# A change to a kernel

A Trainium2 kernel in Tile for eight cores. Each change is traced through the code before it is run; then its result is given, and at the end why.

## The inputs

From the reference program:

~~~python
kernel_name = 'mk_xattn_ffn_d2_seqx_r4_dc2b4e'
~~~

The reference program's inputs, by name, type and shape, before any split over the cores:

~~~text
x: bfloat16 [8, 256, 256]
ctx_1024: bfloat16 [8, 256, 256]
L0_xattn_Wq: bfloat16 [256, 256]
L0_xattn_bq: bfloat16 [256]
L0_xattn_Wk: bfloat16 [256, 256]
L0_xattn_bk: bfloat16 [256]
L0_xattn_Wv: bfloat16 [256, 256]
L0_xattn_bv: bfloat16 [256]
L0_xattn_Wo: bfloat16 [256, 256]
L0_xattn_bo: bfloat16 [256]
L0_ffn_router_weight: bfloat16 [8, 256]
L0_ffn_w1: bfloat16 [8, 512, 256]
L0_ffn_w2: bfloat16 [8, 256, 256]
L1_xattn_Wq: bfloat16 [256, 256]
L1_xattn_bq: bfloat16 [256]
L1_xattn_Wk: bfloat16 [256, 256]
L1_xattn_bk: bfloat16 [256]
L1_xattn_Wv: bfloat16 [256, 256]
L1_xattn_bv: bfloat16 [256]
L1_ffn_router_w: bfloat16 [8, 256]
L1_ffn_actor_w1: bfloat16 [50, 256]
L1_ffn_actor_b1: bfloat16 [50]
L1_ffn_actor_w2: bfloat16 [6, 50]
L1_ffn_actor_b2: bfloat16 [6]
L1_ffn_gate_w: bfloat16 [8, 672, 256]
L1_ffn_up_w: bfloat16 [8, 672, 256]
L1_ffn_down_w: bfloat16 [8, 256, 672]
~~~

## The kernel

This version passes the check below.

~~~python
import concourse.bass as bass
from concourse import mybir
from concourse.masks import make_identity
BF = mybir.dt.bfloat16
H16 = mybir.dt.float16
F = mybir.dt.float32
A = mybir.ActivationFunctionType
AX = mybir.AxisListType
OP = mybir.AluOpType
EPS = 1e-5
RG = [list(range(8))]
def input_shard_spec():
    b = ("core_a", "core_b", "hbm")
    return {"x": (b, None, None), "ctx_1024": (b, None, None)}
class Plan:
    def __init__(self):
        self.free = {"pe": 0.0, "dve": 0.0, "act": 0.0, "pool": 0.0}
        self.w, self.r, self.bank, self.last = {}, {}, {}, 0.0
    def op(self, eng, dur, outs, srcs):
        t = self.free[eng]
        for k in srcs:
            if k in self.w:
                e, x = self.w[k]
                t = max(t, x + (0.2 if e != eng else 0.0 if eng == "pe" else 0.13))
        for k in outs:
            if k in self.w and self.w[k][0] != eng:
                t = max(t, self.w[k][1] + 0.2)
            for e, x in self.r.get(k, {}).items():
                if e != eng:
                    t = max(t, x + 0.2)
        t += dur
        self.free[eng] = t
        for k in outs:
            self.w[k] = (eng, t)
        for k in srcs:
            self.r.setdefault(k, {})[eng] = t
        self.last = max(self.last, t)
    def done(self, k):
        return max([self.w.get(k, ("", 0.0))[1]] + list(self.r.get(k, {}).values()))
    def sync(self):
        t = max(self.free.values())
        for e in self.free:
            self.free[e] = t
class Eng:
    def __init__(self, plan, real, eng):
        self.plan, self.real, self.eng = plan, real, eng
    def __getattr__(self, m):
        f = getattr(self.real, m)
        if m.startswith("dma") or m == "partition_id":
            return f
        def call(*a, **k):
            res = f(*a, **k)
            aps = [x for x in list(a) + list(k.values()) if hasattr(x, "start_partition") and hasattr(x, "shape")]
            out = k.get("out", a[0] if a else None)
            srcs = [x for x in aps if x is not out]
            def size(x):
                n = 1
                for d in x.shape[1:]:
                    n *= d
                return n
            n = max(size(x) for x in aps)
            e = self.eng
            if e == "pe":
                dur = max(size(out) * PE_COL, 0.02)
            elif e == "act":
                dur = 0.05 + n / 1200
            elif e == "pool":
                dur = 0.03 + n / 1900 if m == "memset" else 0.5 if k.get("op") == OP.pow else 0.2 + n * 0.00165 if m != "tensor_copy" else 0.08 + n / 1000
            else:
                fast = all(x.dtype in (H16, BF) and "PSUM" not in str(x.space).upper() for x in aps)
                dur = 0.065 + n / (1920 if fast else 960)
            self.plan.op(e, dur, [out.name], [x.name for x in srcs])
            return res
        return call
PE_COL = 0.00052
LEAD = 0.3
def kernel(tc, ins, outs):
    nc = tc.nc
    from contextlib import ExitStack
    plan = Plan()
    pe, vec = Eng(plan, nc.tensor, "pe"), Eng(plan, nc.vector, "dve")
    act, pool_ = Eng(plan, nc.scalar, "act"), Eng(plan, nc.gpsimd, "pool")
    with ExitStack() as es:
        cst = es.enter_context(tc.sbuf_pool(name="cst", bufs=1))
        class Stream:
            pass
        S = []
        for t in range(2):
            st = Stream()
            st.t, st.rg, st.bulk = t, None, False
            st.wk = es.enter_context(tc.sbuf_pool(name=f"wk{t}", bufs=1))
            st.wk4 = es.enter_context(tc.sbuf_pool(name=f"wq{t}", bufs=4))
            st.wk8 = es.enter_context(tc.sbuf_pool(name=f"wr{t}", bufs=12))
            st.lg = es.enter_context(tc.psum_pool(name=f"plg{t}", bufs=1))
            S.append(st)
        U = [es.enter_context(tc.psum_pool(name=f"pun{i}", bufs=1)) for i in range(4)]
        tr = es.enter_context(tc.psum_pool(name="ptr", bufs=1))
        pfl = es.enter_context(tc.psum_pool(name="pfl", bufs=1))
        es.enter_context(tc.manual_schedule())
        busy = [None, None]
        used = [0, 0, 0, 0, 0]
        def mine_of(t, own2):
            own = [0, 1] if t == 0 else [2, 3]
            return [0, 1, 2, 3] if busy[1 - t] is None and not own2 else own
        pins = [None, None, None, None]
        later = []
        def lead(s):
            return (0.0 if s.bulk else LEAD) + 0.1 * (s.t == 0)
        def post(t, f, s):
            used[4] += 1
            later.append((t - lead(s), used[4], f))
        def pop():
            x = min(later, key=lambda x: x[:2])
            later.remove(x)
            x[2]()
        def pick(t, own2=False):
            free = [i for i in mine_of(t, own2) if pins[i] is None]
            return min(free, key=lambda j: used[j]) if free else None
        def bank(pool, name, dt=F, own2=False):
            if isinstance(pool, int):
                while pick(pool, own2) is None:
                    pop()
                i = pick(pool, own2)
                used[4] += 1
                used[i] = used[4]
                pins[i] = name
                pool = U[i]
            t = pool.tile([128, 512 if dt == F else 1024], dt, tag="b", name=name)
            k = t[:].name
            old = plan.bank.get(id(pool))
            if old is not None:
                plan.r[k] = {"": plan.done(old)}
            plan.bank[id(pool)] = k
            return t
        def unpin(t):
            k = t[:].name
            for i in range(4):
                if plan.bank.get(id(U[i])) == k:
                    pins[i] = None
        def avail(t, own2=False):
            i = pick(t, own2)
            if i is None:
                return None
            k = plan.bank.get(id(U[i]))
            return plan.done(k) + 0.2 if k is not None else 0.0
        def full(name):
            ap = ins[name]
            return ap[tuple(slice(None) for _ in ap.shape)]
        def fl2(ap):
            return ap.rearrange("p a b -> p (a b)")
        W = {}
        QW, KW, KB = {}, {}, {}
        P0, P1 = "L0_xattn_", "L1_xattn_"
        def mkw(key, eng):
            W[key] = cst.tile([128, 3, 256], BF, name=key)
            if key[-1] in "vo":
                eng.memset(W[key][:, 2, :], 0.0)
        def loadw(key, bias, eng, eng2):
            t = W[key]
            eng.dma_start(out=t[:, 0:2, :], in_=full(key).rearrange("(k p) n -> p k n", p=128))
            eng2.dma_start(out=t[0:1, 2, :], in_=full(bias).unsqueeze(0))
        ident1 = cst.tile([128, 1], H16, name="ident1")
        pool_.memset(ident1[:], 1.0)
        zer = cst.tile([128, 128], H16, name="zer")
        vec.memset(zer[:], 1.0)
        flb = [None]
        def fill(n, cols=128):
            if flb[0] == "off":
                return
            if flb[0] is None:
                flb[0] = bank(pfl, "flb")
            for _ in range(n):
                pe.matmul(flb[0][:, 0:cols], zer[:], zer[:, 0:cols], start=True, stop=True, skip_group_check=True)
        ident = cst.tile([128, 128], H16, name="ident")
        make_identity(nc, ident[:])
        xb = cst.tile([128, 2, 256], BF, name="xb")
        ctxT = cst.tile([128, 2, 256], BF, name="ctxT")
        nc.sync.dma_start_transpose(out=ctxT[:], in_=full("ctx_1024").rearrange("o s h -> (o s) h"))
        nc.scalar.dma_start(out=xb[:], in_=full("x").rearrange("o (t p) h -> p (o t) h", p=128))
        VA = {}
        for l in range(2):
            VA[l] = cst.tile([128, 2, 16, 17], H16, name=f"VA{l}")
            pool_.memset(VA[l][:, :, :, 16:17], 1.0)
        for k in ("Wk", "Wq", "Wv", "Wo"):
            mkw(P0 + k, pool_)
        loadw(P0 + "Wk", P0 + "bk", nc.scalar, pool_)
        loadw(P0 + "Wq", P0 + "bq", nc.scalar, pool_)
        QW[0] = cst.tile([128, 3, 16, 32], BF, name="WqP0")
        pool_.memset(QW[0][:, 0:2, :, 16:32], 0.0)
        pool_.memset(QW[0][:, 2], 0.0)
        loadw(P0 + "Wv", P0 + "bv", nc.sync, pool_)
        loadw(P0 + "Wo", P0 + "bo", nc.sync, pool_)
        ones = cst.tile([128, 256], BF, name="ones")
        mhalf = cst.tile([128, 1], F, name="mhalf")
        vec.memset(mhalf[:], -0.5)
        for l in range(2):
            KW[l] = cst.tile([128, 3, 16, 32], BF, name=f"WkP{l}")
            if l == 1:
                QW[l] = cst.tile([128, 3, 16, 32], BF, name="WqP1")
            KB[l] = cst.tile([128, 4, 4, 256], H16, name=f"KB{l}")
        vec.memset(KW[0][:, 0:2, :, 16:32], 0.0)
        vec.memset(KW[0][:, 2], 0.0)
        vec.memset(ones[:], 1.0)
        vec.memset(KB[0][:].rearrange("p a b c -> p (a b c)"), 0.0)
        w1T, w2T, gT, uT, dT = [], [], [], [], []
        w1f = full("L0_ffn_w1").rearrange("e i h -> (e i) h")
        w2f = full("L0_ffn_w2").rearrange("e h i -> (e h) i")
        gf = full("L1_ffn_gate_w").rearrange("e i h -> (e i) h")
        uf = full("L1_ffn_up_w").rearrange("e i h -> (e i) h")
        df = full("L1_ffn_down_w").rearrange("e h i -> (e h) i")
        def ldT(lst, name, shape, src):
            t = cst.tile(shape, BF, name=f"{name}{len(lst)}")
            nc.sync.dma_start_transpose(out=t[:], in_=src)
            lst.append(t)
        for c in range(4):
            ldT(w1T, "w1T", [128, 2, 1024], w1f[c * 1024:(c + 1) * 1024, :])
            if c % 2 == 0:
                ldT(w2T, "w2T", [128, 2, 1024], w2f[c * 512:c * 512 + 1024, :])
        dn = cst.tile([128, 2, 8, 32], BF, name="dn")
        b1z = cst.tile([128, 56], BF, name="b1z")
        pool_.memset(b1z[:], 0.0)
        for b in range(2):
            nc.sync.dma_start(out=dn[:, b], in_=df[:, 640:672].rearrange("(e b p) i -> b p e i", b=2, p=128)[b])
        nc.sync.dma_start(out=b1z[0:1, 0:50], in_=full("L1_ffn_actor_b1").unsqueeze(0))
        nc.sync.dma_start(out=b1z[0:1, 50:56], in_=full("L1_ffn_actor_b2").unsqueeze(0))
        for c in range(4):
            ldT(gT, "gT", [128, 2, 1344], gf[c * 1344:(c + 1) * 1344, :])
            ldT(uT, "uT", [128, 2, 1344], uf[c * 1344:(c + 1) * 1344, :])
            ldT(dT, "dT", [128, 5, 512], df[c * 512:(c + 1) * 512, 0:640])
        def clear_pads(w, eng):
            eng.memset(w[:, 0:2, :, 16:32], 0.0)
            eng.memset(w[:, 2], 0.0)
        def prep_pads(l, eng, nm):
            dst, src = (KW if nm == "k" else QW)[l], W[f"L{l}_xattn_W{nm}"]
            eng.tensor_copy(dst[:, 0:2, :, 0:16], src[:, 0:2, :].rearrange("p k (h d) -> p k h d", d=16))
            eng.tensor_copy(dst[0:1, 2, :, 0:16], src[0:1, 2, :].rearrange("p (h d) -> p h d", d=16))
            eng.memset(dst[0:1, 2, :, 16:17], 4.0 if nm == "k" else (-3.0, -4.0)[l])
        def kv_k(l, pool, gp, dve=False):
            pt = bank(pool, "kps")
            for gi in range(2):
                g = gp * 2 + gi
                for k in range(3):
                    pe.matmul(pt[:, gi * 256:(gi + 1) * 256], fl2(KW[l][:, k, 4 * g:4 * g + 4, :]), ctxT[:, k, :] if k < 2 else ones[:], start=(k == 0), stop=(k == 2))
                if gi == 0:
                    yield
            yield
            kt = S[0].wk.tile([128, 2, 256], H16, name="kt")
            if dve:
                evac(fl2(kt[:]), pt[:], scale=0.25)
            else:
                act.activation(fl2(kt[:]), pt[:], A.Copy, scale=0.25)
            yield
            for j in range(4):
                r = slice(32 * j, 32 * j + 32)
                (pool_ if l == 1 else vec).tensor_copy(KB[l][r, 2 * gp:2 * gp + 2, j, :], kt[r, :, :])
                if l == 1:
                    yield
            yield
        def kv_v(l, pool):
            va = VA[l]
            pt = bank(pool, "vps")
            for kb in range(2):
                for k in range(3):
                    pe.matmul(pt[:, kb * 256:(kb + 1) * 256], ctxT[:, k, kb * 128:(kb + 1) * 128] if k < 2 else ones[:, 0:128], W[f"L{l}_xattn_Wv"][:, k, :], start=(k == 0), stop=(k == 2))
                if kb == 0:
                    yield
            yield
            evac(va[:, :, :, 0:16], pt[:].rearrange("p (k h d) -> p k h d", k=2, d=16))
            yield
        def kv1():
            yield
            flb[0] = "off"
            prep_router()
            yield
            for gp in range(2):
                yield from kv_k(1, pfl, gp, True)
                yield
            yield from kv_v(1, pfl)
            flb[0] = None
        tab = ["exp"]
        tiny = cst.tile([128, 1], F, name="tiny")
        def table(name):
            if tab[0] != name:
                plan.free["act"] += 1.3
                act.activation(tiny[:], mhalf[:], A.Exp if name == "exp" else A.Silu)
                tab[0] = name
        def evac(o, i, dve=None, scale=None):
            n = 1
            for d in o.shape[1:]:
                n *= d
            t = plan.done(i.name) + 0.2
            if max(t, plan.free["act"]) + 0.05 + n / 1200 < max(t, plan.free["dve"]) + 0.065 + n / 960:
                act.activation(o, i, A.Copy, scale=1.0 if scale is None else scale)
            elif scale is None:
                vec.tensor_copy(o, i)
            else:
                vec.tensor_scalar(out=o, in0=i, scalar1=scale, scalar2=None, op0=OP.mult)
        rcs = cst.tile([128, 2, 2, 16], F, name="rcs")
        flag = cst.tile([1, 1], mybir.dt.int32, name="flag")
        def safe():
            assert len(normed) == 4
            ok = cst.tile([128, 2, 2, 16], F, name="ok")
            okl = cst.tile([128, 2, 2, 16], F, name="okl")
            for l, lo, hi in ((0, 0.005, 6e4), (1, 0.005, 6e4)):
                vec.tensor_scalar(out=okl[:, l], in0=rcs[:, l], scalar1=1 / hi, scalar2=None, op0=OP.is_gt)
                vec.scalar_tensor_tensor(out=ok[:, l], in0=rcs[:, l], scalar=1 / lo, in1=okl[:, l], op0=OP.is_lt, op1=OP.mult)
            yield
            om = cst.tile([128, 1], F, name="om")
            vec.tensor_reduce(out=om[:], in_=ok[:].rearrange("p a b c -> p (a b c)"), axis=AX.X, op=OP.min)
            omh = cst.tile([128, 1], H16, name="omh")
            vec.tensor_copy(omh[:], om[:])
            yield
            yield from take()
            fp = bank(tr, "flagps")
            pe.matmul(fp[0:1, 0:1], omh[:], ident1[:], start=True, stop=True)
            yield
            vec.tensor_scalar(out=pay[0][0:1, 256:257], in0=fp[0:1, 0:1], scalar1=-1.0, scalar2=128.0, op0=OP.mult, op1=OP.add)
            trb[0] = False
            sent.append(1)
            yield
        def g_max(l, s):
            nm = s.wk.tile([128, 16, 32], H16, name="nm")
            vec.memset(nm[:], 0.0)
            q1 = s.q1
            for h in range(16):
                sb = bank(s.t, "smax")
                pe.matmul(sb[:, 0:256], q1[:, h // 4, :], KB[l][:, h // 4, h % 4, :], start=True, stop=True)
                vec.tensor_reduce(out=nm[:, h, 16:17], in_=sb[:, 0:256], axis=AX.X, op=OP.max, negate=True)
                unpin(sb)
                yield 0.6
            pt = bank(tr, "nmT", H16)
            for g in range(4):
                pe.transpose(pt[:, g * 128:(g + 1) * 128], fl2(nm[:, 4 * g:4 * g + 4, :]), ident[:])
            s.q1 = s.wk.tile([128, 4, 128], H16, name="q2")
            vec.tensor_tensor(out=fl2(s.q1[:]), in0=fl2(q1[:]), in1=pt[:, 0:512], op=OP.add)
            yield 0.6
        trb = [False]
        normed = []
        def take():
            while trb[0]:
                yield 0.15
            trb[0] = True
        def g_ln(s, src, tag, dve=False, tb=None):
            wk = s.wk
            st = wk.tile([128, 6], F, name="st")
            mv = wk.tile([128, 2], F, name="mv")
            vec.bn_stats(st[:], src)
            yield 0.45
            vec.bn_aggr(mv[:], st[:])
            rstd = wk.tile([128, 1], F, name="rstd")
            vec.tensor_scalar(out=mv[:, 1:2], in0=mv[:, 1:2], scalar1=EPS, scalar2=None, op0=OP.add)
            pool_.tensor_tensor(out=rstd[:], in0=mv[:, 1:2], in1=mhalf[:], op=OP.pow)
            yield 1.15
            xn = wk.tile([128, 256], H16, name="xn")
            vec.tensor_scalar(out=xn[:], in0=src, scalar1=mv[:, 0:1], scalar2=rstd[:], op0=OP.subtract, op1=OP.mult)
            yield 0.45
            if tb is None:
                yield from take()
            pt = bank(tb or tr, "xTps", H16)
            for k in range(2):
                pe.transpose(pt[:, k * 128:(k + 1) * 128], xn[:, k * 128:(k + 1) * 128], ident[:])
            yield 0.3
            s.hT = wk.tile([128, 2, 128], H16, name="hT" + tag)
            evac(fl2(s.hT[:]), pt[:, 0:256], dve)
            if tb is None:
                trb[0] = False
            yield 0.4
        def g_q(l, s, dve=False):
            yield from take()
            qps = bank(tr, "qps")
            for g in range(4):
                for k in range(3):
                    pe.matmul(qps[:, g * 128:(g + 1) * 128], fl2(QW[l][:, k, 4 * g:4 * g + 4, :]), s.hT[:, k, :] if k < 2 else ones[:, 0:128], start=(k == 0), stop=(k == 2))
            yield 0.9
            s.q1 = s.wk.tile([128, 4, 128], H16, name="q1")
            evac(fl2(s.q1[:]), qps[:], dve)
            trb[0] = False
            yield 0.7
        def g_attn(l, s, n):
            ops = s.ops = bank(s.lg, "ops")
            nxt, fin, own2 = [0], [], n == 2
            def scores():
                b = nxt[0]
                nxt[0] += 1
                g, kb = b // 2, b % 2
                sb = bank(s.t, "st", own2=own2)
                for j in range(4):
                    pe.matmul(sb[:, j * 128:(j + 1) * 128], KB[l][:, g, j, kb * 128:(kb + 1) * 128], s.q1[:, g, :], start=True, stop=True)
                post(plan.done(sb[:].name) + 0.15, lambda: exp(b, sb), s)
            def exp(b, sb):
                E = s.wk4.tile([128, 4, 128], H16, name="E")
                act.activation(fl2(E[:]), sb[:], A.Exp)
                unpin(sb)
                t = plan.done(E[:].name) + 0.15
                if nxt[0] < 8:
                    post(t, more, s)
                post(t, lambda: av(b, E), s)
            def more():
                if nxt[0] < 8:
                    scores()
            def av(b, E):
                g, kb = b // 2, b % 2
                for j in range(4):
                    h = 4 * g + j
                    pe.matmul(ops[:, h * 17:h * 17 + 17], E[:, j, :], VA[l][:, kb, h, :], start=(b == 0 and j == 0), stop=(kb == 1), skip_group_check=True)
                fin.append(b)
            for b in range(n):
                scores()
                yield ("at", plan.free["pe"])
            yield ("when", lambda: plan.done(ops[:].name) + 0.1 if len(fin) == 8 else None)
        def g_norm(l, s, src, dve=False):
            wk = s.wk
            ov = s.ops[:, 0:272].rearrange("p (h d) -> p h d", d=17)
            rc = rcs[:, l, s.t, :]
            vec.reciprocal(rc, ov[:, :, 16])
            normed.append(l)
            yield 0.3
            rcb = rc.unsqueeze(2).to_broadcast([128, 16, 16])
            xo = wk.tile([128, 256], F, name=f"xo{l}")
            cx = wk.tile([128, 256], H16 if l == 0 else F, name=f"cx{l}")
            vec.tensor_tensor(out=cx[:].rearrange("p (h d) -> p h d", d=16), in0=ov[:, :, 0:16], in1=rcb, op=OP.mult)
            if l == 0:
                yield 0.5
                yield from take()
                pt = bank(tr, "cTps", H16)
                for k in range(2):
                    pe.transpose(pt[:, k * 128:(k + 1) * 128], cx[:, k * 128:(k + 1) * 128], ident[:])
                yield 0.3
                cT = wk.tile([128, 2, 128], H16, name="cT")
                evac(fl2(cT[:]), pt[:, 0:256], dve)
                trb[0] = False
                yield 0.4
                yield from take()
                po = bank(tr, "wops")
                for k in range(3):
                    pe.matmul(po[:, 0:256], cT[:, k, :] if k < 2 else ones[:, 0:128], W["L0_xattn_Wo"][:, k, :], start=(k == 0), stop=(k == 2))
                yield 0.5
                vec.tensor_tensor(out=xo[:], in0=po[:, 0:256], in1=src, op=OP.add)
                trb[0] = False
                yield 0.5
            else:
                vec.tensor_tensor(out=xo[:], in0=cx[:], in1=src, op=OP.add)
                yield 0.8
            s.x = xo[:]
        rT, aT, dL = [], {}, []
        tri = cst.tile([128, 8, 8], F, name="tri")
        rwn = cst.tile([8, 2, 256], BF, name="rwn")
        aw1n = cst.tile([50, 256], BF, name="aw1n")
        aw2n = cst.tile([6, 50], BF, name="aw2n")
        identb = cst.tile([128, 128], BF, name="identb")
        def loads2():
            g = pool_
            g.dma_start(out=rwn[:, 0, :], in_=full("L0_ffn_router_weight"))
            g.dma_start(out=rwn[:, 1, :], in_=full("L1_ffn_router_w"))
            g.dma_start(out=aw1n[:], in_=full("L1_ffn_actor_w1"))
            g.dma_start(out=aw2n[:], in_=full("L1_ffn_actor_w2"))
            for k in "kvq":
                mkw(P1 + "W" + k, g)
                loadw(P1 + "W" + k, P1 + "b" + k, g, g)
            g.memset(tri[:], 0.0)
            for e in range(1, 8):
                g.memset(tri[:, e, 0:e], 1.0)
            clear_pads(KW[1], g)
            prep_pads(1, g, "k")
            clear_pads(QW[1], g)
        def loads3():
            g = pool_
            prep_pads(1, g, "q")
        def prep_router():
            pt = bank(pfl, "rwps", BF)
            for l in range(2):
                for k in range(2):
                    pe.transpose(pt[:, (2 * l + k) * 8:(2 * l + k) * 8 + 8], rwn[:, l, k * 128:(k + 1) * 128], identb[0:8, 0:8])
            for k in range(2):
                pe.transpose(pt[:, 64 + 64 * k:64 + 64 * k + 50], aw1n[:, k * 128:(k + 1) * 128], identb[0:50, 0:50])
            pe.transpose(pt[0:50, 256:262], aw2n[:], identb[0:6, 0:6])
            r = cst.tile([128, 4, 8], BF, name="rT")
            vec.tensor_copy(fl2(r[:]), pt[:, 0:32])
            rT.append(r)
            a1 = cst.tile([128, 2, 50], BF, name="a1T")
            vec.tensor_copy(a1[:], pt[:, 64:192].rearrange("p (k a) -> p k a", k=2)[:, :, 0:50])
            a2 = cst.tile([50, 6], BF, name="a2T")
            vec.tensor_scalar(out=a2[:], in0=pt[0:50, 256:262], scalar1=0.5, scalar2=None, op0=OP.mult)
            aT["1"], aT["2"] = a1, a2
        def prep_dl():
            flb[0] = None
            yield
            flb[0] = "off"
            pt = bank(pfl, "dlps", BF)
            for gq in range(2):
                for b in range(2):
                    pe.transpose(pt[:, (gq * 2 + b) * 128:(gq * 2 + b) * 128 + 128], fl2(dn[:, b, 4 * gq:4 * gq + 4, :]), identb[:])
            yield 0.6
            d = cst.tile([128, 2, 256], BF, name="dL")
            vec.tensor_copy(fl2(d[:]), pt[:, 0:512])
            dL.append(d)
            flb[0] = None
        def g_router(l, s):
            wk, hT, s.sch, s.sbc, s.early = s.wk, s.hT, None, None, True
            lp = bank(s.lg, "lps")
            for k in range(2):
                pe.matmul(lp[:, 0:8], hT[:, k, :], rT[0][:, 2 * l + k, :], start=(k == 0), stop=(k == 1))
            if l == 1:
                for k in range(2):
                    pe.matmul(lp[0:50, 128:256], aT["1"][:, k, :], hT[:, k, :], start=(k == 0), stop=False, skip_group_check=True)
                pe.matmul(lp[0:50, 128:256], b1z[:, 0:50], ones[:, 0:128], start=False, stop=True, skip_group_check=True)
            yield 0.4
            lg = wk.tile([128, 8], F, name="lg")
            mx = wk.tile([128, 8], F, name="mxl")
            vec.max(mx[:], lp[:, 0:8])
            vec.tensor_copy(lg[:], lp[:, 0:8])
            lg = lg[:]
            if l == 1:
                ax = wk.tile([50, 128], F, name="ax")
                vec.tensor_copy(ax[:], lp[0:50, 128:256])
            s.early = False
            yield 0.3
            gt = wk.tile([128, 8, 8], F, name="gt")
            eq = wk.tile([128, 8, 8], F, name="eq")
            lj = lg.unsqueeze(1).to_broadcast([128, 8, 8])
            le = lg.unsqueeze(2).to_broadcast([128, 8, 8])
            n = 1 if l == 0 else 8
            ld = wk.tile([128, n], F, name="ld")
            vec.tensor_tensor(out=eq[:], in0=lj, in1=le, op=OP.is_equal)
            vec.tensor_scalar(out=ld[:], in0=mx[:, 1:2] if l == 0 else lg, scalar1=mx[:, 0:1], scalar2=None, op0=OP.subtract)
            yield
            th = wk.tile([128, n], F, name="th")
            act.activation(th[:], ld[:], A.Tanh, scale=0.5)
            vec.tensor_tensor(out=gt[:], in0=lj, in1=le, op=OP.is_gt)
            vec.tensor_tensor(out=eq[:], in0=eq[:], in1=tri[:], op=OP.mult)
            vec.tensor_tensor(out=gt[:], in0=gt[:], in1=eq[:], op=OP.add)
            if l == 1:
                a2 = wk.tile([50, 128], F, name="a2")
                pool_.tensor_tensor(out=a2[:], in0=ax[:], in1=ax[:], op=OP.mult)
                pool_.tensor_scalar(out=a2[:], in0=a2[:], scalar1=0.044715, scalar2=1.0, op0=OP.mult, op1=OP.add)
                pool_.tensor_tensor(out=a2[:], in0=a2[:], in1=ax[:], op=OP.mult)
                yield ("at", plan.done(th[:].name) + 0.15)
            else:
                yield
            sch = wk.tile([128, 8], F, name="sch")
            rk = wk.tile([128, 8], F, name="rk")
            ex = wk.tile([128, 8], F, name="ex")
            if l == 0:
                vec.tensor_reduce(out=rk[:], in_=gt[:], axis=AX.X, op=OP.add)
                vec.tensor_scalar(out=ex[:], in0=rk[:], scalar1=1.5, scalar2=None, op0=OP.is_lt)
                vec.tensor_scalar(out=rk[:], in0=rk[:], scalar1=0.5, scalar2=th[:], op0=OP.subtract, op1=OP.mult)
                vec.scalar_tensor_tensor(out=sch[:], in0=rk[:], scalar=0.5, in1=ex[:], op0=OP.add, op1=OP.mult)
                yield 0.9
            else:
                dd = wk.tile([128, 8], F, name="dd")
                sm = wk.tile([128, 1], F, name="sm")
                vec.tensor_scalar(out=dd[:], in0=th[:], scalar1=-1.0, scalar2=1.0, op0=OP.mult, op1=OP.add)
                vec.reciprocal(dd[:], dd[:])
                vec.scalar_tensor_tensor(out=ex[:], in0=th[:], scalar=1.0, in1=dd[:], op0=OP.add, op1=OP.mult)
                yield ("at", max(plan.last, plan.done(a2[:].name) + 0.15))
                act.activation(a2[:], a2[:], A.Tanh, scale=0.7978845608028654)
                vec.tensor_reduce(out=sm[:], in_=ex[:], axis=AX.X, op=OP.add)
                vec.reciprocal(sm[:], sm[:])
                yield 0.6
                ag = wk.tile([50, 128], H16, name="ag")
                vec.scalar_tensor_tensor(out=ag[:], in0=a2[:], scalar=1.0, in1=ax[:], op0=OP.add, op1=OP.mult)
                vec.tensor_scalar(out=ex[:], in0=ex[:], scalar1=sm[:], scalar2=None, op0=OP.mult)
                al = wk.tile([128, 8], F, name="al")
                pool_.memset(al[:], -1e30)
                yield 0.5
                yield from take()
                lp = bank(tr, "act2")
                pe.matmul(lp[:, 256:262], ag[:], aT["2"][:], start=True, stop=False, skip_group_check=True)
                pe.matmul(lp[:, 256:262], ones[:, 0:128], b1z[:, 50:56], start=False, stop=True, skip_group_check=True)
                yield 0.4
                vec.tensor_scalar(out=al[:, 0:6], in0=lp[:, 256:262], scalar1=-30.0, scalar2=30.0, op0=OP.max, op1=OP.min)
                trb[0] = False
                vec.tensor_reduce(out=rk[:], in_=gt[:], axis=AX.X, op=OP.add)
                mx = wk.tile([128, 8], F, name="mx")
                mi = wk.tile([128, 8], mybir.dt.uint32, name="mi")
                vec.max(mx[:], al[:])
                yield 0.4
                vec.max_index(mi[:], mx[:], al[:])
                kf = wk.tile([128, 1], F, name="kf")
                vec.tensor_copy(kf[:], mi[:, 0:1])
                vec.scalar_tensor_tensor(out=sch[:], in0=rk[:], scalar=kf[:], in1=ex[:], op0=OP.is_le, op1=OP.mult)
                scr = wk.tile([128, 8, 32], H16, name="scr")
                pool_.tensor_copy(scr[:], sch[:].unsqueeze(2).to_broadcast([128, 8, 32]))
                yield 0.6
            s.sch = sch
            if l == 1:
                yield from take()
                bp = bank(tr, "bp")
                for gq in range(2):
                    pe.matmul(bp[:, gq * 128:gq * 128 + 128], fl2(scr[:, 4 * gq:4 * gq + 4, :]), ident[:], start=True, stop=True)
                yield
                sbc = wk.tile([128, 256], H16, name="sbc")
                vec.tensor_copy(sbc[:], bp[:, 0:256])
                s.sbc = sbc
                trb[0] = False
        def mgu(l, e, b):
            if l == 0:
                c = (e % 2) * 512 + b * 128
                w = w1T[e // 2]
                return [w[:, k, c:c + 128] for k in range(2)], [w[:, k, c + 256:c + 384] for k in range(2)], w2T[e // 4][:, b, (e % 4) * 256:(e % 4) * 256 + 256]
            c, ei = e // 2, e % 2
            o = ei * 672 + b * 128
            return [gT[c][:, k, o:o + 128] for k in range(2)], [uT[c][:, k, o:o + 128] for k in range(2)], dT[c][:, b, ei * 256:ei * 256 + 256]
        def g_units(l, s, dst):
            hT, src = s.hT, s.x
            rg = s.rg
            if rg is None:
                rg = Gen(g_router(l, s))
                rg.step()
                extra.append(rg)
            s.rg = None
            if l == 0:
                groups = [[(e, b) for b in range(2)] for e in range(8)]
            else:
                groups = [[(e, b) for b in range(5)] for e in range(8)]
                groups.insert(4, [(None, 0), (None, 1)])
            blocks = [(g, i, x) for g, grp in enumerate(groups) for i, x in enumerate(grp)]
            total = len(blocks) // 2
            y, n, As = [], {"gu": 0, "blk": 0, "sum": 0}, {}
            wait, waits = [], []
            s.bulk = True
            acc = s.wk.tile([128, 256], F, name="acc")
            def sig(u, ps):
                sv = s.wk4.tile([128, 256], H16, name="s")
                tanh = tab[0] == "exp"
                if not tanh:
                    act.activation(sv[:], ps[:, 0:256], A.Silu)
                else:
                    act.activation(sv[:], ps[:, 0:256], A.Tanh, scale=0.5)
                post(plan.done(sv[:].name) + 0.15, lambda: mul(u, ps, sv, tanh), s)
            def mul(u, ps, sv, tanh):
                a = s.wk8.tile([128, 256], H16, name="a")
                if not tanh:
                    vec.tensor_tensor(out=a[:], in0=sv[:], in1=ps[:, 256:512], op=OP.mult)
                else:
                    p = s.wk4.tile([128, 256], H16, name="p")
                    vec.scalar_tensor_tensor(out=p[:], in0=sv[:], scalar=1.0, in1=ps[:, 0:256], op0=OP.add, op1=OP.mult)
                    vec.scalar_tensor_tensor(out=a[:], in0=p[:], scalar=0.5, in1=ps[:, 256:512], op0=OP.mult, op1=OP.mult)
                unpin(ps)
                if blocks[2 * u][2][0] is not None:
                    post(plan.done(a[:].name) + 0.15, lambda: ready(u, a), s)
                elif s.sbc is None:
                    wait.append((u, a))
                else:
                    scale(u, a)
            def scale(u, a):
                a2 = s.wk8.tile([128, 256], H16, name="a")
                vec.tensor_tensor(out=a2[:], in0=a[:], in1=s.sbc[:], op=OP.mult)
                post(plan.done(a2[:].name) + 0.15, lambda: ready(u, a2), s)
            def ready(u, a):
                As[u] = a
                downs()
            def downs():
                while n["blk"] // 2 in As:
                    u, ii = n["blk"] // 2, n["blk"] % 2
                    g, i, (e, b) = blocks[n["blk"]]
                    if g - n["sum"] >= 2:
                        return
                    if not y:
                        while s.early:
                            rg.step()
                        y.append(bank(s.lg, "y"))
                    w = dL[0][:, b, :] if e is None else mgu(l, e, b)[2]
                    last = i == len(groups[g]) - 1
                    k = y[0][:].name
                    plan.r.pop(k, None)
                    pe.matmul(y[0][:, g % 2 * 256:g % 2 * 256 + 256], As[u][:, ii * 128:ii * 128 + 128], w, start=(i == 0), stop=last, skip_group_check=True)
                    n["blk"] += 1
                    if last:
                        post(plan.free["pe"] + 0.15, lambda g=g: total_(g), s)
            def total_(g):
                if groups[g][0][0] is not None and s.sch is None or waits and waits[0] < g:
                    waits.append(g)
                    return
                yh = y[0][:, g % 2 * 256:g % 2 * 256 + 256]
                e = groups[g][0][0]
                end = g == len(groups) - 1
                vec.scalar_tensor_tensor(out=dst if end else acc[:], in0=yh, scalar=1.0 if e is None else s.sch[:, e:e + 1], in1=src if g == 0 else acc[:], op0=OP.mult, op1=OP.add)
                n["sum"] += 1
                if not end:
                    post(plan.free["dve"] + 0.15, downs, s)
            def scores():
                if s.sch is not None and waits:
                    w = list(waits)
                    waits.clear()
                    for g in w:
                        total_(g)
                if s.sbc is not None and wait:
                    scale(*wait.pop())
            for u in range(total):
                if avail(s.t) is None:
                    yield ("when", lambda: avail(s.t))
                scores()
                if n["gu"] - n["blk"] // 2 > 9:
                    def ok():
                        scores()
                        return plan.free["pe"] if n["gu"] - n["blk"] // 2 <= 9 else None
                    yield ("when", ok)
                ps = bank(s.t, "gu")
                if blocks[2 * u][2][0] is not None:
                    ws = [mgu(l, *blocks[2 * u + ii][2]) for ii in range(2)]
                    for wi in range(2):
                        for ii in range(2):
                            c = wi * 256 + ii * 128
                            for k in range(2):
                                pe.matmul(ps[:, c:c + 128], ws[ii][wi][k], hT[:, k, :], start=(k == 0), stop=(k == 1))
                else:
                    for gq in range(2):
                        for ei in range(4):
                            e = 4 * gq + ei
                            c, o = e // 2, (e % 2) * 672 + 640
                            r = slice(32 * ei, 32 * ei + 32)
                            for wi, w in enumerate((gT, uT)):
                                sl = slice(wi * 256 + gq * 128, wi * 256 + gq * 128 + 128)
                                for k in range(2):
                                    pe.matmul(ps[r, sl], w[c][:, k, o:o + 32], hT[:, k, :], start=(k == 0), stop=(k == 1), tile_position=(0, 32 * ei), skip_group_check=True)
                n["gu"] += 1
                post(plan.done(ps[:].name) + 0.15, lambda u=u, ps=ps: sig(u, ps), s)
                t = avail(s.t)
                yield ("when", lambda: avail(s.t)) if t is None else ("at", max(plan.free["pe"], t))
            def done():
                scores()
                return plan.free["dve"] if n["sum"] == len(groups) else None
            yield ("when", done)
            if rg in extra:
                extra.remove(rg)
            s.bulk = False
            s.x = dst
            yield
        pay = [cst.tile([128, n], BF, name=f"pay{n}") for n in (258, 256)]
        every = [cst.tile([128, 8, n], BF, name=f"every{n}") for n in (258, 256)]
        mine = [p[:, 0:256] for p in pay]
        pool_.memset(pay[0][:, 256:258], 0.0)
        o = outs[0][:, :, :].rearrange("r (t p) h -> p r t h", p=128)
        sent = []
        def send(t):
            with tc.collective(replica_groups=RG, shared_outs=[every[t][:]], sems=1) as cc:
                (recv,) = cc.sems
                inc = cc.remote_dma_broadcast_einops(every[t][:], pay[t][:], remote_sem=recv, repeat="R p f -> S p R f")
                cc.wait_inc(recv, inc, acquire=[every[t][:]])
            nc.sync.dma_start(out=o[:, :, t, :], in_=every[t][:, :, 0:256])
        def first():
            yield ("when", lambda: plan.free["pe"] if sent else None)
            send(0)
            yield ("at", plan.free["pe"] + 6.0)
            vec.tensor_reduce(out=flag[:], in_=every[0][0:1, :, 256], axis=AX.X, op=OP.max)
            yield
        def wide(s, g):
            busy[s.t] = "wide"
            yield from g
            busy[s.t] = None
        class Gen:
            def __init__(self, *gs):
                self.g, self.at, self.live, self.when, self.s = cat(*gs), 0.0, True, None, None
            @property
            def ready(self):
                if self.when is not None:
                    t = self.when()
                    if t is None:
                        return 1e9
                    self.at, self.when = t, None
                return self.at
            def step(self):
                while self.ready >= 1e9:
                    if later:
                        pop()
                    else:
                        min((g for g in extra if g.live and g is not self), key=lambda g: g.at).step()
                plan.last = 0.0
                try:
                    d = next(self.g)
                except StopIteration:
                    self.live = False
                    return
                if isinstance(d, tuple):
                    if d[0] == "at":
                        self.at = d[1]
                    else:
                        self.when = d[1]
                else:
                    self.at = plan.last if plan.last else max(self.at, plan.free["pe"]) + 0.15
            def rest(self):
                while self.live:
                    self.step()
        side, extra = [], []
        def until(c):
            yield ("when", lambda: plan.free["pe"] if c() else None)
        def early(l, s):
            s.rg = Gen(g_router(l, s))
            s.rg.step()
            extra.append(s.rg)
            yield 0.1
        def seg(*gens):
            while gens[0].live:
                c = [(g.ready - (lead(g.s) if g.s else 0.0), i, g) for i, g in enumerate(list(gens) + extra) if g.live]
                t, _, g = min(c, key=lambda x: x[:2])
                if later:
                    x = min(later, key=lambda x: x[:2])
                    if x[0] <= t:
                        t, g = x[0], None
                while side and side[0].live and t - plan.free["pe"] > 0.12:
                    if side[0].ready > plan.free["pe"] + 0.05:
                        break
                    side[0].step()
                n = int((t - plan.free["pe"] - 0.05) * 0.8 / (128 * PE_COL))
                if 0 < n and t < 1e8:
                    fill(min(n, 40))
                if g is None:
                    pop()
                else:
                    g.step()
        def cat(*gens):
            for g in gens:
                yield from g() if callable(g) else g
        def do(f):
            def g():
                f()
                return
                yield
            return g
        A_, B_ = S
        fill(70)
        lnA, lnB = g_ln(A_, xb[:, 0, :], "a", True), g_ln(B_, xb[:, 1, :], "a", True, B_.lg)
        next(lnA)
        next(lnB)
        next(lnA)
        next(lnB)
        prep_pads(0, vec, "k")
        next(lnA)
        for _ in kv_k(0, U[0], 0):
            pass
        next(lnA)
        next(lnA)
        prep_pads(0, vec, "q")
        for _ in kv_k(0, U[1], 1):
            pass
        next(lnB)
        for _ in kv_v(0, U[2]):
            pass
        for _ in g_q(0, A_):
            pass
        loads2()
        next(lnB)
        next(lnB)
        vec.tensor_copy(identb[:], ident[:])
        x2 = [s.wk.tile([128, 256], F, name="x2") for s in S]
        vec.memset(KB[1][:].rearrange("p a b c -> p (a b c)"), 0.0)
        plan.sync()
        qb_ = Gen(g_q(0, B_, True))
        qb_.at = plan.free["pe"] + 1.5
        seg(Gen(wide(A_, g_attn(0, A_, 4))), qb_)
        qb_.rest()
        kv = Gen(kv1())
        def routers():
            loads3()
            while not rT:
                kv.step()
        ca = Gen(g_norm(0, A_, xb[:, 0, :], True), lambda: g_ln(A_, A_.x, "m", True), do(routers),
                 lambda: wide(A_, g_units(0, A_, x2[0][:])),
                 lambda: g_ln(A_, A_.x, "a"), lambda: g_q(1, A_), do(kv.rest), do(lambda: table("exp")), lambda: wide(A_, g_attn(1, A_, 2)),
                 lambda: g_norm(1, A_, A_.x), do(lambda: extra.append(Gen(prep_dl()))), lambda: g_ln(A_, A_.x, "m"), lambda: early(1, A_),
                 lambda: until(lambda: tab[0] == "silu"), lambda: wide(A_, g_units(1, A_, mine[0])), do(lambda: extra.append(Gen(first()))))
        cb_ = Gen(wide(B_, g_attn(0, B_, 2)), do(lambda: table("silu")), lambda: g_norm(0, B_, xb[:, 1, :]), lambda: g_ln(B_, B_.x, "m"),
                  lambda: wide(B_, g_units(0, B_, x2[1][:])),
                  lambda: g_ln(B_, B_.x, "a"), lambda: g_q(1, B_), lambda: wide(B_, g_attn(1, B_, 2)),
                  do(lambda: table("silu")), lambda: g_norm(1, B_, B_.x), lambda: g_ln(B_, B_.x, "m"), do(lambda: extra.append(Gen(safe()))),
                  lambda: wide(B_, g_units(1, B_, mine[1])))
        ca.s, cb_.s = S
        seg(ca, cb_, kv)
        seg(cb_, kv)
        for g in extra:
            g.rest()
        fv = nc.values_load(flag[0:1, 0:1], min_val=0, max_val=128)
        with tc.If(fv > 0):
            busy[0] = busy[1] = "again"
            tab[0] = "exp"
            for s in S:
                s.x = xb[:, s.t, :]
                for l in range(2):
                    dst = x2[s.t][:] if l == 0 else mine[s.t]
                    for f in (lambda: g_ln(s, s.x, "a"), lambda: g_q(l, s), lambda: g_max(l, s), lambda: g_attn(l, s, 2),
                              lambda: g_norm(l, s, s.x), lambda: g_ln(s, s.x, "m"), lambda: g_units(l, s, dst)):
                        Gen(f).rest()
                        while later:
                            pop()
            send(0)
        send(1)
~~~

## The check

Each version is built for the chip and then run in the instruction-level simulator with its race detector on. The run must end, and the outputs must be finite and agree with the reference within bounds. A version can fail by a data race, a semaphore race, a deadlock, NaN or inf, wrong values, a read of memory that it has not written, or a refusal by the build. The simulator fills memory that was never written with NaN and refuses most reads of bytes that still belong to an earlier tile. Tile gives a tile its slot at its first write; tiles of one tag take their slots in the order in which the code first writes them, while other ready work may be reordered; a deadlock over slots is found when the kernel is built. The race detector takes semaphore waits and drains, with what follows from them, as order. Queue order serves between TensorE's matmuls and transposes, except in the row-tile case below; on another engine it does not order a compute instruction's write after an earlier compute instruction's read, whatever the distance. It also counts as data races, when nothing orders them, two engines on one PSUM bank and 32-partition quadrant, reads included; two matmuls from different row tiles of one tiling mode into one bank and quadrant; and two Pool instructions in which different Q7 cores both read or both write the same 16 partitions, the cores being counted from each operand's start partition. A wait on an engine's compute instruction covers its earlier compute instructions. Most reads of SBUF or PSUM bytes last written under another tensor's name are refused, padding included.

## Change 1, to the kernel above

~~~diff
--- before.py
+++ after.py
@@ -132,6 +132,14 @@
                 plan.r[k] = {"": plan.done(old)}
             plan.bank[id(pool)] = k
             return t
+        def slot(s, k, name, dt=F):
+            t = s.lg.tile([128, 256 if dt == F else 512], dt, tag=f"h{k}", name=name)
+            key = t[:].name
+            old = plan.bank.get((s.t, k))
+            if old is not None:
+                plan.r[key] = {"": plan.done(old)}
+            plan.bank[(s.t, k)] = key
+            return t
         def unpin(t):
             k = t[:].name
             for i in range(4):
@@ -356,7 +364,7 @@
             yield 0.45
             if tb is None:
                 yield from take()
-            pt = bank(tb or tr, "xTps", H16)
+            pt = bank(tr, "xTps", H16) if tb is None else slot(s, 0, "xTps", H16)
             for k in range(2):
                 pe.transpose(pt[:, k * 128:(k + 1) * 128], xn[:, k * 128:(k + 1) * 128], ident[:])
             yield 0.3
@@ -377,7 +385,8 @@
             trb[0] = False
             yield 0.7
         def g_attn(l, s, n):
-            ops = s.ops = bank(s.lg, "ops")
+            ops = s.ops = [slot(s, k, "ops") for k in range(2)]
+            s.cx = s.wk.tile([128, 256], H16 if l == 0 else F, name=f"cx{l}")
             nxt, fin, own2 = [0], [], n == 2
             def scores():
                 b = nxt[0]
@@ -402,23 +411,27 @@
                 g, kb = b // 2, b % 2
                 for j in range(4):
                     h = 4 * g + j
-                    pe.matmul(ops[:, h * 17:h * 17 + 17], E[:, j, :], VA[l][:, kb, h, :], start=(b == 0 and j == 0), stop=(kb == 1), skip_group_check=True)
+                    c = h % 8 * 17
+                    pe.matmul(ops[g // 2][:, c:c + 17], E[:, j, :], VA[l][:, kb, h, :], start=(b % 4 == 0 and j == 0), stop=(kb == 1), skip_group_check=True)
                 fin.append(b)
+                if b == 3:
+                    post(plan.free["pe"] + 0.15, lambda: divide(l, s, 0), s)
             for b in range(n):
                 scores()
                 yield ("at", plan.free["pe"])
-            yield ("when", lambda: plan.done(ops[:].name) + 0.1 if len(fin) == 8 else None)
+            yield ("when", lambda: plan.done(ops[1][:].name) + 0.1 if len(fin) == 8 else None)
+        def divide(l, s, hf):
+            ov = s.ops[hf][:, 0:136].rearrange("p (h d) -> p h d", d=17)
+            rc = rcs[:, l, s.t, hf * 8:hf * 8 + 8]
+            vec.reciprocal(rc, ov[:, :, 16])
+            vec.tensor_tensor(out=s.cx[:, hf * 128:hf * 128 + 128].rearrange("p (h d) -> p h d", d=16), in0=ov[:, :, 0:16],
+                              in1=rc.unsqueeze(2).to_broadcast([128, 8, 16]), op=OP.mult)
         def g_norm(l, s, src, dve=False):
             wk = s.wk
-            ov = s.ops[:, 0:272].rearrange("p (h d) -> p h d", d=17)
-            rc = rcs[:, l, s.t, :]
-            vec.reciprocal(rc, ov[:, :, 16])
+            divide(l, s, 1)
             normed.append(l)
-            yield 0.3
-            rcb = rc.unsqueeze(2).to_broadcast([128, 16, 16])
+            cx = s.cx
             xo = wk.tile([128, 256], F, name=f"xo{l}")
-            cx = wk.tile([128, 256], H16 if l == 0 else F, name=f"cx{l}")
-            vec.tensor_tensor(out=cx[:].rearrange("p (h d) -> p h d", d=16), in0=ov[:, :, 0:16], in1=rcb, op=OP.mult)
             if l == 0:
                 yield 0.5
                 yield from take()
@@ -497,7 +510,7 @@
             flb[0] = None
         def g_router(l, s):
             wk, hT, s.sch, s.sbc, s.early = s.wk, s.hT, None, None, True
-            lp = bank(s.lg, "lps")
+            lp = slot(s, 0, "lps")
             for k in range(2):
                 pe.matmul(lp[:, 0:8], hT[:, k, :], rT[0][:, 2 * l + k, :], start=(k == 0), stop=(k == 1))
             if l == 1:
@@ -616,7 +629,7 @@
                 groups.insert(4, [(None, 0), (None, 1)])
             blocks = [(g, i, x) for g, grp in enumerate(groups) for i, x in enumerate(grp)]
             total = len(blocks) // 2
-            y, n, As = [], {"gu": 0, "blk": 0, "sum": 0}, {}
+            y, n, As = {}, {"gu": 0, "blk": 0, "sum": 0}, {}
             wait, waits = [], []
             s.bulk = True
             acc = s.wk.tile([128, 256], F, name="acc")
@@ -656,15 +669,13 @@
                     g, i, (e, b) = blocks[n["blk"]]
                     if g - n["sum"] >= 2:
                         return
-                    if not y:
+                    if i == 0:
                         while s.early:
                             rg.step()
-                        y.append(bank(s.lg, "y"))
+                        y[g] = slot(s, g % 2, "y")
                     w = dL[0][:, b, :] if e is None else mgu(l, e, b)[2]
                     last = i == len(groups[g]) - 1
-                    k = y[0][:].name
-                    plan.r.pop(k, None)
-                    pe.matmul(y[0][:, g % 2 * 256:g % 2 * 256 + 256], As[u][:, ii * 128:ii * 128 + 128], w, start=(i == 0), stop=last, skip_group_check=True)
+                    pe.matmul(y[g][:], As[u][:, ii * 128:ii * 128 + 128], w, start=(i == 0), stop=last, skip_group_check=True)
                     n["blk"] += 1
                     if last:
                         post(plan.free["pe"] + 0.15, lambda g=g: total_(g), s)
@@ -672,10 +683,9 @@
                 if groups[g][0][0] is not None and s.sch is None or waits and waits[0] < g:
                     waits.append(g)
                     return
-                yh = y[0][:, g % 2 * 256:g % 2 * 256 + 256]
                 e = groups[g][0][0]
                 end = g == len(groups) - 1
-                vec.scalar_tensor_tensor(out=dst if end else acc[:], in0=yh, scalar=1.0 if e is None else s.sch[:, e:e + 1], in1=src if g == 0 else acc[:], op0=OP.mult, op1=OP.add)
+                vec.scalar_tensor_tensor(out=dst if end else acc[:], in0=y[g][:], scalar=1.0 if e is None else s.sch[:, e:e + 1], in1=src if g == 0 else acc[:], op0=OP.mult, op1=OP.add)
                 n["sum"] += 1
                 if not end:
                     post(plan.free["dve"] + 0.15, downs, s)
~~~

### Trace

1. The diff, hunk by hunk.
- New `slot(s, k, name, dt)`: allocates in `s.lg` under tag `h0` or `h1`, shape [128, 256] fp32 or [128, 512] fp16, with plan bookkeeping keyed `(s.t, k)`.
- `g_ln`: the `tb` case takes `slot(s, 0, "xTps", H16)`; otherwise it still takes `tr`.
- `g_attn`: `ops` becomes two tiles, h0 and h1; `s.cx` is allocated here.
- `av`: output goes to `ops[g // 2]` at column `h % 8 * 17`, with start at b = 0 and b = 4; `divide(l, s, 0)` is posted after b = 3.
- New `divide`: reciprocal and multiply on one half, columns 0:136. `g_norm` calls it for half 1 and uses `s.cx`.
- `g_router`: `lp` goes to tag h0.
- `g_units`: `y` becomes a dict of tiles on tags h0/h1 by group parity; the matmul and `total_` use `y[g]`; `plan.r.pop` is removed.

2. `slot` sizes. [128, 256] fp32 is 1024 bytes per partition and [128, 512] fp16 is 1024 bytes, so both tags hold half a PSUM bank of data. `bank` makes 512 fp32 or 1024 two-byte elements, which is 2048 bytes, one whole bank. The names suggest that h0 and h1 are meant to be halves of the bank which `plg{t}` held before. Question: does a pool pack two 1 KiB tags into one bank? Tile pads each PSUM tile to one bank, and two live tiles never share a bank. Tags are separate slot families, each with `bufs` slots. So h0 and h1 need one bank each, whatever their 1 KiB of contents.

3. Bank count before the change, from the pools opened in the `ExitStack`. `plg0` and `plg1` have `bufs=1` and only tag `b`: 2 banks. `pun0` to `pun3` have tag `b`, `bufs=1`: 4 banks. `ptr` takes 1, `pfl` takes 1. The total is 8. The Trainium skill's PSUM page gives 8 banks of 2 KiB per partition, so the passing version uses PSUM exactly, with no bank left.

4. Bank count after. Question: does tag `b` in `plg` disappear? Its former users are `bank(tb or tr, ...)` with `B_.lg`, `bank(s.lg, "ops")`, `bank(s.lg, "lps")` and `bank(s.lg, "y")`. All four are rewritten to `slot`, so no `b` remains in those pools. Each `plg{t}` now has h0 and h1, hence 2 banks, and both streams together take 4. The sum is 4 + 4 + 1 + 1 = 10 banks, or 20 KiB per partition against 16 KiB. None of the pools is closed before the end of the kernel, since all are entered on the same `es`, so lifetimes cannot be overlaid. Both tags are really used in both streams: `ops = [slot(s, k, "ops") for k in range(2)]` is written at h0 for b 0..3 and at h1 for b 4..7, for A and for B. The excess is two banks.

5. Does any reading of the padding bring it to 8? Only if two 1 KiB slots could lie in one bank. That reading is tested for its consequence: `divide(l, s, 0)` on VectorE reads h0 while TensorE writes h1 with b = 4..7, in the same bank and on all four quadrants. The Trainium skill's PSUM page says that such a pair collides even on disjoint columns. Ordering kept per tile would not hold those apart. So packing would not be harmless either; with padding the case does not arise and space is what runs out.

6. `av` arithmetic. For h = 0, c = 0; for h = 7, c = 119, ending at 136; for h = 8, c = 0 in `ops[1]`; for h = 15, c = 119. All fit in 256. Start at b = 0, j = 0 clears the bank's bits for h0, and b = 4, j = 0 for h1. With separate banks, the other heads' kb = 0 matmuls find clear bits and overwrite, and kb = 1 adds. The values are right when each half's blocks run in order, and exps run in order on ScalarE so the avs are posted at rising times.

7. `divide` half 0 and `s.cx`. Question: can `g_norm` read columns 0:128 of `s.cx` before the posted call is traced? It is posted at `plan.free["pe"] + 0.15` with b = 3, while `g_norm` follows the wait for eight entries in `fin` plus `done(ops[1]) + 0.1`. `pop` takes the least time, and b = 7's av follows an exp later on ScalarE, so the post precedes it; in `seg` any remaining one is popped when its time is at or before the generator's. This closes. `rc` writes `rcs[:, l, s.t, 0:8]` and `8:16`, covering all 16 columns that `safe` reads.

8. Operands. Reciprocal reads strided fp32 PSUM and writes SBUF fp32. The multiply has one PSUM tensor and one SBUF broadcast, so it has a single PSUM input, legal for VectorE. `cx` is [128, 256], with halves of 128 viewed as 8 × 16, matching `ov[:, :, 0:16]`.

9. Tag rotation in `g_units`. Group g takes h(g % 2); `if g - n["sum"] >= 2: return` lets group 2 start only after the sum of group 0 has been traced, so the reader of the old `y` tile is recorded before the new tile's first write. `lps` uses h0 and is read before `s.early` turns False; `y[0]` is made after `while s.early: rg.step()`. No cycle over these slots appears.

10. `lps` for l = 1 writes columns 128:256, inside 256 columns. `xTps` in fp16 uses 256 of 512. Nothing goes out of bounds.

11. Weighing. The arithmetic and the orders of the rewritten attention and unit loops hold up. The fault is the count in step 4: ten bank-padded PSUM slots where eight exist, all alive together. It is met in allocation, ahead of any simulation, and is independent of schedule. The less likely alternative is packing within a bank, which would turn into a bank conflict. The forecast is a refusal by the build for lack of PSUM space.

Verdict before the run: the build refuses it (chance of passing: 6 in 100).

### Result

The version was refused by the build.

~~~text
ValueError: Not enough space for pool "ptr" with 2 kb per partition, max_allocated=0 in MemoryType.PSUM. There was 0 banks left
Pool allocated at kernel.py:124
~~~

## Why change 1 failed

Another version passed the same check. Against the failing version (the hunks that bear on the fault; 2 others are left out):

~~~diff
--- before.py
+++ after.py
@@ -132,14 +132,6 @@
                 plan.r[k] = {"": plan.done(old)}
             plan.bank[id(pool)] = k
             return t
-        def slot(s, k, name, dt=F):
-            t = s.lg.tile([128, 256 if dt == F else 512], dt, tag=f"h{k}", name=name)
-            key = t[:].name
-            old = plan.bank.get((s.t, k))
-            if old is not None:
-                plan.r[key] = {"": plan.done(old)}
-            plan.bank[(s.t, k)] = key
-            return t
         def unpin(t):
             k = t[:].name
             for i in range(4):
@@ -364,7 +356,7 @@
             yield 0.45
             if tb is None:
                 yield from take()
-            pt = bank(tr, "xTps", H16) if tb is None else slot(s, 0, "xTps", H16)
+            pt = bank(tb or tr, "xTps", H16)
             for k in range(2):
                 pe.transpose(pt[:, k * 128:(k + 1) * 128], xn[:, k * 128:(k + 1) * 128], ident[:])
             yield 0.3
@@ -385,8 +377,7 @@
             trb[0] = False
             yield 0.7
         def g_attn(l, s, n):
-            ops = s.ops = [slot(s, k, "ops") for k in range(2)]
-            s.cx = s.wk.tile([128, 256], H16 if l == 0 else F, name=f"cx{l}")
+            ops = s.ops = bank(s.lg, "ops")
             nxt, fin, own2 = [0], [], n == 2
             def scores():
                 b = nxt[0]
@@ -510,7 +497,7 @@
             flb[0] = None
         def g_router(l, s):
             wk, hT, s.sch, s.sbc, s.early = s.wk, s.hT, None, None, True
-            lp = slot(s, 0, "lps")
+            lp = bank(s.lg, "lps")
             for k in range(2):
                 pe.matmul(lp[:, 0:8], hT[:, k, :], rT[0][:, 2 * l + k, :], start=(k == 0), stop=(k == 1))
             if l == 1:
@@ -667,27 +654,29 @@
                 while n["blk"] // 2 in As:
                     u, ii = n["blk"] // 2, n["blk"] % 2
                     g, i, (e, b) = blocks[n["blk"]]
-                    if g - n["sum"] >= 2:
+                    if n["sum"] < g - g % 2:
                         return
-                    if i == 0:
+                    if not y:
                         while s.early:
                             rg.step()
-                        y[g] = slot(s, g % 2, "y")
+                        y.append(bank(s.lg, "y"))
                     w = dL[0][:, b, :] if e is None else mgu(l, e, b)[2]
                     last = i == len(groups[g]) - 1
-                    pe.matmul(y[g][:], As[u][:, ii * 128:ii * 128 + 128], w, start=(i == 0), stop=last, skip_group_check=True)
+                    pe.matmul(y[0][:, g % 2 * 256:g % 2 * 256 + 256], As[u][:, ii * 128:ii * 128 + 128], w, start=(i == 0), stop=last, skip_group_check=True)
                     n["blk"] += 1
-                    if last:
-                        post(plan.free["pe"] + 0.15, lambda g=g: total_(g), s)
+                    if last and (g % 2 or g == len(groups) - 1):
+                        for k in range(g - g % 2, g + 1):
+                            post(plan.free["pe"] + 0.15, lambda k=k: total_(k), s)
             def total_(g):
                 if groups[g][0][0] is not None and s.sch is None or waits and waits[0] < g:
                     waits.append(g)
                     return
+                yh = y[0][:, g % 2 * 256:g % 2 * 256 + 256]
                 e = groups[g][0][0]
                 end = g == len(groups) - 1
-                vec.scalar_tensor_tensor(out=dst if end else acc[:], in0=y[g][:], scalar=1.0 if e is None else s.sch[:, e:e + 1], in1=src if g == 0 else acc[:], op0=OP.mult, op1=OP.add)
+                vec.scalar_tensor_tensor(out=dst if end else acc[:], in0=yh, scalar=1.0 if e is None else s.sch[:, e:e + 1], in1=src if g == 0 else acc[:], op0=OP.mult, op1=OP.add)
                 n["sum"] += 1
-                if not end:
+                if g % 2:
                     post(plan.free["dve"] + 0.15, downs, s)
             def scores():
                 if s.sch is not None and waits:
~~~

The rule comes from the Trainium skill and the message together: PSUM has 8 banks per partition, and a PSUM tile is padded to a whole bank. The new `slot` allocates `[128, 256 if dt == F else 512]` under `tag=f"h{k}"`, 1 KiB of contents, but each tag holds its own slot. Pools `plg0` and `plg1`, with `bufs=1`, go from the single tag `b` to `h0` and `h1`, so they need two banks each.

All pools enter the same `es` and stay open together. The four `plg` banks and the four of `pun0` to `pun3` make 8. The next pool, `ptr`, asks for "2 kb per partition" and finds "0 banks left". `pfl` would have wanted a tenth bank. The starting kernel fits exactly: 2 + 4 + 1 + 1 = 8.

The repair deletes `slot` and returns `xTps`, `ops`, `lps` and `y` to `bank(...)`, so each `plg` pool again needs one bank. This cures the shortage. `y` again holds two 256-column halves of one bank. The test `n["sum"] < g - g % 2` now holds the next pair's matmuls until both sums of the pair before have been issued, and the paired posts hold those sums until the pair's last matmul has been issued.

On a chip. The build refuses this version, so no program exists and nothing reaches a chip.

The trace in hindsight. The forecast was right, by the real cause. Step 4 decided it: two tags in each of two `plg` pools give 4 + 4 + 1 + 1 = 10 bank-sized slots against 8, with no pool closed early. Step 3's count of 8 for the starting kernel recounts correctly. The message settles the doubt of step 5: the two 1 KiB tags were not packed into one bank, since nothing was left when `ptr` was reached. Steps 6 to 10, on start flags, halves, operands and tag rotation, were not run.

To carry over. When a change splits one PSUM tile into smaller tiles under separate tags, and no tile is above 2 KiB per partition, count tags times `bufs` over all open pools as whole banks against 8, however few bytes each tile holds.
